# Retimed stage positions in the software pipeline of the memory-attention layer

A Trainium2 kernel in raw Bass, reviewed for correctness before it was run.

## The reference

~~~python
import numpy as np
import jax
import jax.numpy as jnp
def _softmax(x, axis=-1):
    return jax.nn.softmax(x, axis=axis)
def _gelu(x):
    return jax.nn.gelu(x, approximate=True)
def _silu(x):
    return jax.nn.silu(x)
def _sigmoid(x):
    return jax.nn.sigmoid(x)
def _layernorm(x, axis=-1, eps=1e-05):
    m = jnp.mean(x, axis=axis, keepdims=True)
    v = jnp.var(x, axis=axis, keepdims=True)
    return (x - m) / jnp.sqrt(v + eps)
def _scatter_add(tgt, idx, src, axis=0):
    return tgt.at[idx].add(src)
def _segment_sum(src, seg, n):
    return jax.ops.segment_sum(src, seg, n)
kernel_name = 'mk_decoder_postln_d1_seqx_r8_1e11f3'
def setup_inputs(seed: int=0):
    np.random.seed(seed)
    _w = jnp.asarray
    def _rec_inputs():
        import jax
        import jax.numpy as jnp
        _rk = jax.random.key(seed)
        x = -0.0002928 + 1 * jax.random.normal(jax.random.fold_in(_rk, 1), (32, 64, 256), jnp.float32)
        _lenS = 64 - jax.random.randint(jax.random.fold_in(_rk, 7), (32,), 0, max(1, 64 // 4) + 1, jnp.int32)
        _lenS2 = 64 - jax.random.randint(jax.random.fold_in(_rk, 8), (32,), 0, max(1, 64 // 4) + 1, jnp.int32)
        _ctx_512P = jax.random.normal(jax.random.fold_in(_rk, 11), (32, 16, 64), jnp.float32)
        _ctx_512c = jax.random.dirichlet(jax.random.fold_in(_rk, 511), 0.3 * jnp.ones((16,), jnp.float32), (32, 64))
        _ctx_512t = jnp.einsum('bsk,bkd->bsd', _ctx_512c, _ctx_512P)
        _ctx_512t = _ctx_512t * jax.lax.rsqrt(jnp.mean(jnp.square(_ctx_512t)) + 1e-12) * 0.953939
        ctx_512 = 0.000227908 + 0.99994 * (_ctx_512t + 0.3 * jax.random.normal(jax.random.fold_in(_rk, 611), (32, 64, 64), jnp.float32))
        return (x, ctx_512)
    x, ctx_512 = _rec_inputs()
    def _L0_attn_setup():
        import jax, jax.numpy as jnp
        import numpy as np
        NUM_STEPS = 3
        NUM_HEADS = 8
        HEAD_DIM = 128
        EPS = 1e-05
        def layernorm(x, g, b):
            mu = jnp.mean(x, -1, keepdims=True)
            var = jnp.mean(jnp.square(x - mu), -1, keepdims=True)
            return (x - mu) * jax.lax.rsqrt(var + EPS) * g + b
        def entmax15(x):
            x = (x - jnp.max(x, -1, keepdims=True)) / 2.0
            xs = jnp.flip(jnp.sort(x, -1), -1)
            rho = jnp.arange(1, x.shape[-1] + 1, dtype=x.dtype)
            mean = jnp.cumsum(xs, -1) / rho
            meansq = jnp.cumsum(xs * xs, -1) / rho
            ss = rho * (meansq - jnp.square(mean))
            tau = mean - jnp.sqrt(jnp.clip((1.0 - ss) / rho, 0.0, None))
            support = jnp.sum(tau <= xs, -1, keepdims=True)
            tau_star = jnp.take_along_axis(tau, support - 1, -1)
            return jnp.square(jnp.clip(x - tau_star, 0.0, None))
        key = jax.random.key(seed)
        ks = jax.random.split(key, 6)
        B, S, Hd, Md, N = (2, 128, 256, 128, 256)
        THD = NUM_HEADS * HEAD_DIM
        return {'hidden': jax.random.normal(ks[0], (B, S, Hd), jnp.float32), 'memory': jax.random.normal(ks[1], (N, Md), jnp.float32), 'Wq': jax.random.normal(ks[2], (THD, Hd), jnp.float32) / np.float32(np.sqrt(Hd)), 'Wk': jax.random.normal(ks[3], (THD, Md), jnp.float32) / np.float32(np.sqrt(Md)), 'Wv': jax.random.normal(ks[4], (THD, Md), jnp.float32) / np.float32(np.sqrt(Md)), 'Wo': jax.random.normal(ks[5], (Hd, THD), jnp.float32) / np.float32(np.sqrt(THD)), 'log_beta': jnp.full((NUM_HEADS,), float(np.log(1.0 / np.sqrt(HEAD_DIM))), jnp.float32), 'g_state': jnp.ones((Hd,), jnp.float32), 'b_state': jnp.zeros((Hd,), jnp.float32), 'g_mem': jnp.ones((Md,), jnp.float32), 'b_mem': jnp.zeros((Md,), jnp.float32)}
    _L0_attn_all = _L0_attn_setup()
    _L0_attn_in = {k: v for k, v in _L0_attn_all.items() if k in ('memory', 'Wq', 'Wk', 'Wv', 'Wo', 'log_beta', 'g_state', 'b_state', 'g_mem', 'b_mem')}
    del _L0_attn_all
    def _L0_xattn_setup():
        import jax, jax.numpy as jnp
        import numpy as np
        B, S, L = (2, 128, 128)
        DIM_Q, H, K, D_C, D_CQ, R = (256, 16, 128, 64, 192, 64)
        def _rope_tables(seq_len, dim, dtype):
            inv_freq = 1.0 / 10000.0 ** (jnp.arange(0, dim, 2, dtype=dtype) / dim)
            t = jnp.arange(seq_len, dtype=dtype)
            freqs = t[:, None] * inv_freq[None, :]
            sin = jnp.repeat(jnp.sin(freqs), 2, axis=-1)
            cos = jnp.repeat(jnp.cos(freqs), 2, axis=-1)
            return (sin, cos)
        def _rotate_half(x):
            h = x.shape[-1] // 2
            return jnp.concatenate([-x[..., h:], x[..., :h]], axis=-1)
        key = jax.random.key(seed)
        ks = jax.random.split(key, 8)
        s_in = 1.0 / np.sqrt(DIM_Q)
        s_k = 1.0 / np.sqrt(K)
        s_cq = 1.0 / np.sqrt(D_CQ)
        s_c = 1.0 / np.sqrt(D_C)
        return {'hidden_q': jax.random.normal(ks[0], (B, S, DIM_Q), jnp.float32), 'kv_c': jax.random.normal(ks[1], (B, L, D_C), jnp.float32), 'Wq': jax.random.normal(ks[2], (H * K, DIM_Q), jnp.float32) * s_in, 'w_kc_q': jax.random.normal(ks[3], (H, K, D_CQ), jnp.float32) * s_k, 'w_kc_kv': jax.random.normal(ks[4], (H, K, D_C), jnp.float32) * s_k, 'W_qr': jax.random.normal(ks[5], (H, D_CQ, R), jnp.float32) * s_cq / np.sqrt(R), 'W_kr': jax.random.normal(ks[6], (H, D_C, R), jnp.float32) * s_c, 'Wo': jax.random.normal(ks[7], (DIM_Q, H * K), jnp.float32) * s_k}
    _L0_xattn_all = _L0_xattn_setup()
    _L0_xattn_in = {k: v for k, v in _L0_xattn_all.items() if k in ('Wq', 'w_kc_q', 'w_kc_kv', 'W_qr', 'W_kr', 'Wo')}
    del _L0_xattn_all
    def _L0_ffn_setup():
        import jax, jax.numpy as jnp
        import numpy as np
        key = jax.random.key(seed)
        k1, k2, k3, k4 = jax.random.split(key, 4)
        B, S, D_IN, D_OUT = (4, 512, 256, 256)
        x = jax.random.normal(k1, (B, S, D_IN), dtype=jnp.float32)
        weight = jax.random.normal(k2, (D_OUT, D_IN), dtype=jnp.float32) * 0.02
        scale_weight = jax.random.uniform(k3, (D_OUT,), dtype=jnp.float32, minval=0.5, maxval=1.5)
        bias = jax.random.normal(k4, (D_OUT,), dtype=jnp.float32) * 0.02
        return {'x': x, 'weight': weight, 'scale_weight': scale_weight, 'bias': bias}
    _L0_ffn_all = _L0_ffn_setup()
    _L0_ffn_in = {k: v for k, v in _L0_ffn_all.items() if k in ('weight', 'scale_weight', 'bias')}
    del _L0_ffn_all
    return {'x': x, 'ctx_512': ctx_512, 'L0_attn_memory': _L0_attn_in['memory'], 'L0_attn_Wq': _L0_attn_in['Wq'], 'L0_attn_Wk': _L0_attn_in['Wk'], 'L0_attn_Wv': _L0_attn_in['Wv'], 'L0_attn_Wo': _L0_attn_in['Wo'], 'L0_attn_log_beta': _L0_attn_in['log_beta'], 'L0_attn_g_state': _L0_attn_in['g_state'], 'L0_attn_b_state': _L0_attn_in['b_state'], 'L0_attn_g_mem': _L0_attn_in['g_mem'], 'L0_attn_b_mem': _L0_attn_in['b_mem'], 'L0_xattn_Wq': _L0_xattn_in['Wq'], 'L0_xattn_w_kc_q': _L0_xattn_in['w_kc_q'], 'L0_xattn_w_kc_kv': _L0_xattn_in['w_kc_kv'], 'L0_xattn_W_qr': _L0_xattn_in['W_qr'], 'L0_xattn_W_kr': _L0_xattn_in['W_kr'], 'L0_xattn_Wo': _L0_xattn_in['Wo'], 'L0_ffn_weight': _L0_ffn_in['weight'], 'L0_ffn_scale_weight': _L0_ffn_in['scale_weight'], 'L0_ffn_bias': _L0_ffn_in['bias']}
def reference(x, ctx_512, L0_attn_memory, L0_attn_Wq, L0_attn_Wk, L0_attn_Wv, L0_attn_Wo, L0_attn_log_beta, L0_attn_g_state, L0_attn_b_state, L0_attn_g_mem, L0_attn_b_mem, L0_xattn_Wq, L0_xattn_w_kc_q, L0_xattn_w_kc_kv, L0_xattn_W_qr, L0_xattn_W_kr, L0_xattn_Wo, L0_ffn_weight, L0_ffn_scale_weight, L0_ffn_bias):
    import jax
    import jax.numpy as jnp
    def _L0_attn_ref(hidden, memory, Wq, Wk, Wv, Wo, log_beta, g_state, b_state, g_mem, b_mem):
        import jax, jax.numpy as jnp
        import numpy as np
        NUM_STEPS = 3
        NUM_HEADS = 8
        HEAD_DIM = 128
        EPS = 1e-05
        def layernorm(x, g, b):
            mu = jnp.mean(x, -1, keepdims=True)
            var = jnp.mean(jnp.square(x - mu), -1, keepdims=True)
            return (x - mu) * jax.lax.rsqrt(var + EPS) * g + b
        def entmax15(x):
            x = (x - jnp.max(x, -1, keepdims=True)) / 2.0
            xs = jnp.flip(jnp.sort(x, -1), -1)
            rho = jnp.arange(1, x.shape[-1] + 1, dtype=x.dtype)
            mean = jnp.cumsum(xs, -1) / rho
            meansq = jnp.cumsum(xs * xs, -1) / rho
            ss = rho * (meansq - jnp.square(mean))
            tau = mean - jnp.sqrt(jnp.clip((1.0 - ss) / rho, 0.0, None))
            support = jnp.sum(tau <= xs, -1, keepdims=True)
            tau_star = jnp.take_along_axis(tau, support - 1, -1)
            return jnp.square(jnp.clip(x - tau_star, 0.0, None))
        B, S, _ = hidden.shape
        N = memory.shape[0]
        H, hd = (NUM_HEADS, HEAD_DIM)
        Q = layernorm(hidden, g_state, b_state) @ Wq.T
        mn = layernorm(memory, g_mem, b_mem)
        K = (mn @ Wk.T).reshape(N, H, hd).transpose(1, 0, 2)
        V = (mn @ Wv.T).reshape(N, H, hd).transpose(1, 0, 2)
        xi = Q.reshape(B, S, H, hd).transpose(0, 2, 1, 3)
        beta = jnp.exp(log_beta)[None, :, None, None]
        for _ in range(NUM_STEPS):
            scores = jnp.einsum('bhsd,hnd->bhsn', xi, K) * beta
            w = entmax15(scores)
            xi = jnp.einsum('bhsn,hnd->bhsd', w, V)
        out = xi.transpose(0, 2, 1, 3).reshape(B, S, H * hd) @ Wo.T
        return out
    def _L0_xattn_ref(hidden_q, kv_c, Wq, w_kc_q, w_kc_kv, W_qr, W_kr, Wo):
        import jax, jax.numpy as jnp
        import numpy as np
        B, S, L = (2, 128, 128)
        DIM_Q, H, K, D_C, D_CQ, R = (256, 16, 128, 64, 192, 64)
        def _rope_tables(seq_len, dim, dtype):
            inv_freq = 1.0 / 10000.0 ** (jnp.arange(0, dim, 2, dtype=dtype) / dim)
            t = jnp.arange(seq_len, dtype=dtype)
            freqs = t[:, None] * inv_freq[None, :]
            sin = jnp.repeat(jnp.sin(freqs), 2, axis=-1)
            cos = jnp.repeat(jnp.cos(freqs), 2, axis=-1)
            return (sin, cos)
        def _rotate_half(x):
            h = x.shape[-1] // 2
            return jnp.concatenate([-x[..., h:], x[..., :h]], axis=-1)
        b, s, _ = hidden_q.shape
        l = kv_c.shape[1]
        q_hk = (hidden_q @ Wq.T).reshape(b, s, H, K)
        q_big = jnp.einsum('bshk,hkq->bshq', q_hk, w_kc_q)
        sin, cos = _rope_tables(l, D_C, kv_c.dtype)
        kv_rope = kv_c * cos[None] + _rotate_half(kv_c) * sin[None]
        q_r = jnp.einsum('bshq,hqr->bhsr', q_big, W_qr)
        k_r = jnp.einsum('bld,hdr->bhlr', kv_rope, W_kr)
        scores = jnp.einsum('bhsr,bhlr->bhsl', q_r, k_r)
        attn = jax.nn.softmax(scores, axis=-1)
        ctx_c = jnp.einsum('bhsl,bld->bhsd', attn, kv_rope)
        ctx_lat = jnp.einsum('bhsd,hkd->bshk', ctx_c, w_kc_kv)
        out = ctx_lat.reshape(b, s, H * K) @ Wo.T
        return out
    def _L0_ffn_ref(x, weight, scale_weight, bias):
        import jax, jax.numpy as jnp
        import numpy as np
        w = weight * scale_weight[:, None]
        out = jnp.einsum('bsi,oi->bso', x, w) + bias
        return out
    x = _layernorm(x + _L0_attn_ref(x, L0_attn_memory, L0_attn_Wq, L0_attn_Wk, L0_attn_Wv, L0_attn_Wo, L0_attn_log_beta, L0_attn_g_state, L0_attn_b_state, L0_attn_g_mem, L0_attn_b_mem), axis=-1)
    x = _layernorm(x + _L0_xattn_ref(x, ctx_512, L0_xattn_Wq, L0_xattn_w_kc_q, L0_xattn_w_kc_kv, L0_xattn_W_qr, L0_xattn_W_kr, L0_xattn_Wo), axis=-1)
    x = _layernorm(x + _L0_ffn_ref(x, L0_ffn_weight, L0_ffn_scale_weight, L0_ffn_bias), axis=-1)
    return x
_drawn_inputs = setup_inputs
def setup_inputs(seed=0):
    import zlib
    import numpy as np
    out = dict(_drawn_inputs(seed))
    spreads = {'L0_attn_log_beta': (-2.4260151386260986, 0.2),
     'L0_attn_g_state': (1.0, 0.2),
     'L0_attn_b_state': (0.0, 0.1),
     'L0_attn_g_mem': (1.0, 0.2),
     'L0_attn_b_mem': (0.0, 0.1)}
    factors = {'L0_ffn_bias': 3.264}
    for name, (base, spread) in spreads.items():
        noise = np.random.default_rng([zlib.crc32(name.encode()), seed]).standard_normal(out[name].shape)
        drawn = base * np.exp(spread * noise) if base else spread * noise
        out[name] = jnp.asarray(drawn.astype(out[name].dtype))
    for name, factor in factors.items():
        out[name] = (out[name] * factor).astype(out[name].dtype)
    return out
~~~

## The kernel before

This version passed the check below.

Parts that the change does not touch are left out, as marked.

~~~python
from contextlib import ExitStack
import concourse.bass as bass
from concourse import mybir
P = 128
F32 = mybir.dt.float32
I32 = mybir.dt.int32
ALU = mybir.AluOpType
ACT = mybir.ActivationFunctionType
AX_X = mybir.AxisListType.X
RED_MAX = bass.bass_isa.ReduceOp.max
EPS = 1e-5
BATCH, SEQ, HID = 32, 64, 256
ROWS = BATCH * SEQ
TILES = ROWS // P
SLOTS = 4
PASSES = TILES // SLOTS
CT = HID // P
HEADS, MEM = 8, 256
NT = MEM // P
STEPS = 3
XH, XD, XQ, XR = 16, 64, 192, 64
PAIRS = XH // 2
QS = XQ // 2
N_SMALL = 9
U_MAX = 1.0 - MEM ** -0.5
QUICK = dict(evals=4, first=(0.909, 1.202, 0.152), slots=SLOTS)
GENERAL = dict(evals=8, first=(1.0, 1.0, 0.0), slots=1)
LAST_STEP = 3e-3
class Pipeline:
    def __init__(self, stages, period, slots=SLOTS):
        self.slots, self.passes = slots, TILES // slots
        self.order = []
        for j in range(slots):
            for pos, *what in stages:
                at = pos + j * period / slots
                late = at >= period
                self.order.append((at - period if late else at, not late, j, late, tuple(what)))
        self.order.sort(key=lambda r: r[:3])
        self.order = [(j, late, what) for _, _, j, late, what in self.order]
    def play(self, eng, run):
        def last_use(now, k, names):
            uses = [u for u, (_, _, what) in enumerate(self.order) if what[0] in names]
            first, last = isinstance(now, int) and now == 0, isinstance(now, int) and now == self.passes
            here = [u for u in uses if u < k and not (first and self.order[u][1]) and not (last and not self.order[u][1])]
            if here:
                j, late, what = self.order[here[-1]]
                return (now - 1 if late else now), j, what
            if first:
                return None
            j, late, what = self.order[uses[-1]]
            assert not late
            return now - 1, j, what
        def stage(now, k):
            j, late, what = self.order[k]
            run(now - 1 if late else now, lambda *names: last_use(now, k, names), j, what)
        for k, (_, late, _) in enumerate(self.order):
            if not late:
                stage(0, k)
        with eng.Fori(1, self.passes) as now:
            for k in range(len(self.order)):
                stage(now, k)
        for k, (_, late, _) in enumerate(self.order):
            if late:
                stage(self.passes, k)
def memory_pipeline(evals, slots):
    step_len = 4 * evals + 4
    one = [(1.5, "norm_in", 0, 0), (2.5, "turn_in", 0, 0)]
    for s in range(STEPS):
        first = 8 + s * step_len
        last = first + 4 * (evals - 1)
        one += [(first - 3.4, "scores", s, 0), (first - 0.75, "row_max", s, 0)]
        for e in range(evals):
            b = first + 4 * e
            one += [(b, "resid_lo", s, e), (b + 0.1, "resid_hi", s, e), (b + 0.3, "moments", s, e),
                    (b + 1.35, "sums", s, e), (b + 1.4, "root", s, e), (b + 1.45, "inverse", s, e),
                    (b + 1.5, "newton", s, e), (b + 3.2, "clip", s, e)]
        one += [(last + 3.25, "weights", s, 0), (last + 3.5, "turn_weights", s, 0), (last + 4.5, "square_weights", s, 0)]
    one += [(last + 4.6, "project", 0, 0), (last + 6.6, "norm_out", 0, 0)]
    return Pipeline(one, 0 + STEPS * step_len, slots)
def latent_pipeline():
    names = ["fetch", "turn_x", "queries", "scores", "shift", "exp", "sum", "normalise", "turn_probs", "contexts",
             "project", "residual"]
    return Pipeline([(k, n) for k, n in enumerate(names)], len(names))
def dense_pipeline():
    return Pipeline([(0, "norm_in"), (1, "turn"), (2.6, "dense"), (3.3, "residual")], 4)
def prep_jobs():
    jobs = [("wk_t", i) for i in range(2)] + [("wv_t", i) for i in range(2)] + [("mem_t", 0)]
    jobs += [("k_t", i) for i in range(4)] + [("v_t", i) for i in range(4)]
    jobs += [("wo_t", i) for i in range(4)]
    jobs += [("wqr_t", i) for i in range(6)] + [("wkr_t", i) for i in range(2)]
    jobs += [("g", i) for i in range(4)]
    jobs += [("xwo_t", i) for i in range(8)]
    for i in range(4):
        jobs += [("j", 4 * i + k) for k in range(4)] + [("a", i)]
    jobs += [("b", i) for i in range(4)] + [("ffn_t", 0)]
    jobs += [("score_in", h) for h in range(HEADS)]
    jobs += [("score_step", h) for h in range(HEADS)]
    jobs += [("value_out", h) for h in range(HEADS)]
    return jobs
def decoder_kernel(nc, x, ctx_kv, memory, Wq, Wk, Wv, Wo, log_beta, g_state, b_state, g_mem, b_mem,
                   xWq, w_kc_q, w_kc_kv, W_qr, W_kr, xWo, ffn_w, ffn_scale, ffn_bias,
                   rope_cos, rope_sin, out):
    jobs = prep_jobs()
    job_no = {job: n for n, job in enumerate(jobs)}
    with ExitStack() as ctx:
        def sb(name, shape, dt=F32):
            return ctx.enter_context(nc.sbuf_tensor(name, shape, dt))
        def sem(name):
            return ctx.enter_context(nc.semaphore(name))
        def per_slot(name):
            return [sem(f"{name}{j}") for j in range(SLOTS)]
        rows = sb("rows", [P, TILES * HID])
        weights_s = sb("weights_s", [P, 3 * HEADS * 2 * HID])
        latent_q_w = sb("latent_q_w", [P, CT, XH * XD])
        latent_o_w = sb("latent_o_w", [P, PAIRS, HID])
        ffn_wt = sb("ffn_wt", [P, CT, HID])
        ident = sb("ident", [P, P])
        bias_rows = sb("bias_rows", [P, HID])
        beta = sb("beta", [P, HEADS])
        g_col, b_col = sb("g_col", [P, CT]), sb("b_col", [P, CT])
        gm_col, bm_col = sb("gm_col", [P, 1]), sb("bm_col", [P, 1])
        ffn_s = sb("ffn_s", [P, CT])
        cos_sb, sin_sb = sb("cos_sb", [P, 2, XD]), sb("sin_sb", [P, 2, XD])
        stats = sb("stats", [P, SLOTS, 6])
        mem_stats, mem_mv = sb("mem_stats", [P, NT, 6]), sb("mem_mv", [P, NT, 2])
        mem_var, mem_std, mem_rstd = (sb(n, [P, NT]) for n in ("mem_var", "mem_std", "mem_rstd"))
        tile_stats = sb("tile_stats", [P, TILES, 6])
        tile_mv = sb("tile_mv", [P, TILES, 2])
        tile_var, tile_std, tile_rstd = (sb(n, [P, TILES]) for n in ("tile_var", "tile_std", "tile_rstd"))
        small = {n: sb(n, [P, SLOTS, HEADS]) for n in
                 ("neg_max", "one_less_max", "resid_sum", "sum_mean", "sq_sum", "sq_root", "inv_sum", "gap", "delta",
                  "first_delta", "neg_u", "neg_u_raw")}
        moments = sb("moments", [P, SLOTS, HEADS, 3])
        step2, step4, unsettled = (sb(n, [P, SLOTS, HEADS]) for n in ("step2", "step4", "unsettled"))
        worst, worst_all = sb("worst", [P, 1]), sb("worst_all", [P, 1])
        too_far = sb("too_far", [P, 1])
        flag = sb("flag", [P, 1], I32)
        neg_u_start, first_scale = sb("neg_u_start", [P, 2, HEADS]), sb("first_scale", [P, 2, HEADS])
        tile_mv_flat = tile_mv[:, :, :].rearrange("p t k -> p (t k)")
        tile_stats_flat = tile_stats[:, :, :].rearrange("p t k -> p (t k)")
        work = sb("work", [P, 27648])
        def carve(region, at, *dims):
            n = 1
            for d in dims:
                n *= d
            view = region[:, at:at + n]
            if len(dims) == 1:
                return view
            names = "abcd"[:len(dims)]
            return view.rearrange(f"p ({' '.join(names)}) -> p {' '.join(names)}",
                                  **{k: d for k, d in zip(names[1:], dims[1:])})
        score_in_w = carve(weights_s, 0, HEADS, CT, MEM)
        score_step_w = carve(weights_s, 4096, HEADS, NT, MEM)
        value_out_w = carve(weights_s, 8192, HEADS, NT, HID)
        xwo_raw = carve(weights_s, 0, CT, XH * P)
        xwq_raw = carve(weights_s, 4096, XH, HID)
        kcq_raw = carve(weights_s, 8192, XH, XQ)
        ffn_raw = carve(weights_s, 11264, CT, HID)
        ffn_scaled = carve(weights_s, 11776, CT, HID)
        kckv_pad = carve(rows, 0, XH, P)
        wqr_raw = carve(rows, 2048, 24, XR)
        wkr_raw = carve(rows, 3584, 8, XR)
        mem_raw = carve(work, 0, NT, P)
        mem_hat = carve(work, 256, NT, P)
        mem_t = carve(work, 512, MEM)
        wk_raw = carve(work, 1024, HEADS, P)
        wv_raw = carve(work, 2048, HEADS, P)
        wq_raw = carve(work, 3072, HEADS, HID)
        wo_raw = carve(work, 5120, CT, HEADS * P)
        wk_t = carve(work, 7168, HEADS * P)
        wv_t = carve(work, 8192, HEADS * P)
        k_t = carve(work, 9216, HEADS, MEM)
        v_t = carve(work, 11264, HEADS, MEM)
        wo_t = carve(work, 13312, HEADS, HID)
        xwo_t = carve(work, 15360, XH, HID)
        wqr_t = carve(work, 19456, XH * XQ)
        wkr_t = carve(work, 22528, XH * XD)
        g_sb = carve(work, 23552, XH, 2, XD)
        j_sb = carve(work, 25600, 4, 2 * HID)
        resid0 = carve(work, 0, SLOTS, HEADS, MEM)
        resid = carve(work, 8192, SLOTS, HEADS, MEM)
        weights_t = carve(work, 16384, SLOTS, HEADS, NT * P)
        x_hat = carve(work, 24576, SLOTS, HID)
        x_hat_t = carve(work, 25600, SLOTS, CT, P)
        y_row = carve(work, 26624, SLOTS, HID)
        lat_q_t = carve(work, 0, SLOTS, PAIRS, P)
        probs = carve(work, 4096, SLOTS, XH, XD)
        probs_t = carve(work, 8192, SLOTS, PAIRS, P)
        lat_c_t = carve(work, 12288, SLOTS, PAIRS, P)
        lat_x = carve(work, 16384, SLOTS, HID)
        lat_x_t = carve(work, 17408, SLOTS, CT, P)
        kv_in = carve(work, 18432, SLOTS, 2, XD)
        kv_cos = carve(work, 18944, SLOTS, 2, XD)
        kv_rot = carve(work, 19456, SLOTS, 2, XD)
        kv_diag = carve(work, 19968, SLOTS, 2, P)
        kv_diag_t = carve(work, 20992, SLOTS, 2, P)
        row_nmax, row_sum, row_inv = (carve(work, 22016 + 64 * k, SLOTS, XH) for k in range(3))
        x2 = carve(work, 0, SLOTS, HID)
        x2_t = carve(work, 1024, SLOTS, CT, P)
        out_row = carve(work, 2048, SLOTS, HID)
        x2_bias = carve(work, 3072, SLOTS, HID)
        banks = ctx.enter_context(nc.psum_tensor("banks", [P, 8, 512], F32))
        def pbank(b, n, *dims):
            view = banks[:, b:b + n, :].rearrange("p b n -> p (b n)")
            if not dims:
                return view
            names = "abc"[:len(dims)]
            return view.rearrange(f"p ({' '.join(names)}) -> p {' '.join(names)}",
                                  **{k: d for k, d in zip(names[1:], dims[1:])})
        ps_scores = pbank(0, 4, HEADS, MEM)
        ps_turn = pbank(4, 4, HEADS, NT, P)
        ps_turn_flat = pbank(4, 4)
        pl_q, pl_s, pl_p, pl_c = pbank(0, 2, PAIRS, P), pbank(2, 2, XH, XD), pbank(4, 2, PAIRS, P), pbank(6, 2, PAIRS, P)
        pd_turn = [pbank(j, 1, 4, P)[:, 0:CT, :] for j in range(SLOTS)]
        pd_dense = [pbank(4 + j, 1)[:, 0:HID] for j in range(SLOTS)]
        ld_mem, ld_kv, ld_wo, ld_wq, ld_small, ld_qr, ld_xo, ld_xq, ld_x, ld_ffn, ld_pad = (sem(n) for n in
            ("ld_mem", "ld_kv", "ld_wo", "ld_wq", "ld_small", "ld_qr", "ld_xo", "ld_xq", "ld_x", "ld_ffn", "ld_pad"))
        setup = sem("setup")
        prep_filled = sem("prep_filled")
        prep_emptied = [sem("prep_emptied_act"), sem("prep_emptied_dve")]
        prep_chain = sem("prep_chain")
        mem_var_ready, mem_std_ready, mem_ready, beta_ready, pad_ready, ffn_scaled_ready = (sem(n) for n in
            ("mem_var_ready", "mem_std_ready", "mem_ready", "beta_ready", "pad_ready", "ffn_scaled_ready"))
        x_stats_ready = sem("x_stats_ready")
        row_summed, row_stored = per_slot("row_summed"), per_slot("row_stored")
        norm_step, tile_var_ready, tile_std_ready = sem("norm_step"), sem("tile_var_ready"), sem("tile_std_ready")
        flag_step = sem("flag_step")
        kv_read = per_slot("kv_read")
        layer_1_sems = []
        def slot_sems(scope, name, slots=SLOTS):
            return [scope.enter_context(nc.semaphore(f"{name}{j}")) for j in range(slots)]
        def load_x(sp, done):
            sp.dma_start(rows[:, :].rearrange("p (t c) -> p t c", c=HID),
                         x.rearrange("(t p) c -> p t c", p=P)).then_inc(done, 16)
        def x_stats(dve, loaded):
            dve.wait_ge(loaded, 16)
            for t in range(TILES):
                ins = nc.vector.bn_stats(tile_stats[:, t, :], rows[:, HID * t:HID * (t + 1)])
            ins.then_inc(x_stats_ready, 1)
        def row_norms(dve, n, step, var_ready, std_ready):
            for t in range(TILES):
                ins = nc.vector.bn_aggr(tile_mv[:, t, :], tile_stats[:, t, :])
            ins.then_inc(step, 1)
            dve.wait_ge(step, 2 * n + 1)
            nc.vector.tensor_scalar(tile_var[:, :], tile_mv[:, :, 1], EPS, None, ALU.add).then_inc(var_ready, 1)
            dve.wait_ge(std_ready, n + 1)
            nc.vector.reciprocal(tile_rstd[:, :], tile_std[:, :]).then_inc(step, 1)
            dve.wait_ge(step, 2 * n + 2)
        def row_roots(act, n, var_ready, std_ready):
            act.wait_ge(var_ready, n + 1)
            nc.scalar.activation(tile_std[:, :], tile_var[:, :], ACT.Sqrt).then_inc(std_ready, 1)
        def at_tile(tile):
            if isinstance(tile, int):
                return (rows[:, tile * HID:(tile + 1) * HID], tile_mv[:, tile, 0:1], tile_rstd[:, tile:tile + 1])
            return (rows[:, bass.ds(tile * HID, HID)], tile_mv_flat[:, bass.ds(tile * 2, 1)],
                    tile_rstd[:, bass.ds(tile, 1)])
        def store_row(pool, summed, stored_, tile, total, j):
            pool.wait_ge(summed[j], total + 1)
            if isinstance(tile, int):
                dst, st = rows[:, tile * HID:(tile + 1) * HID], tile_stats[:, tile, :]
            else:
                dst, st = rows[:, bass.ds(tile * HID, HID)], tile_stats_flat[:, bass.ds(tile * 6, 6)]
            nc.gpsimd.tensor_copy(dst, y_row[:, j, :]).then_inc(stored_[j], 1)
            nc.gpsimd.tensor_copy(st, stats[:, j, :]).then_inc(stored_[j], 1)
        with nc.Block() as block:
            @block.sync
            def _(sp):
                sp.dma_start(mem_raw, memory.rearrange("(t p) c -> p t c", p=P)).then_inc(ld_mem, 16)
                sp.dma_start(wk_raw, Wk.rearrange("(h p) c -> p h c", p=P)).then_inc(ld_kv, 16)
                sp.dma_start(wv_raw, Wv.rearrange("(h p) c -> p h c", p=P)).then_inc(ld_kv, 16)
                sp.dma_start(wo_raw, Wo.rearrange("(t p) c -> p t c", p=P)).then_inc(ld_wo, 16)
                sp.dma_start(wqr_raw, W_qr.rearrange("h q r -> (h q) r").rearrange("(t p) r -> p t r", p=P)).then_inc(ld_qr, 16)
                sp.dma_start(wkr_raw, W_kr.rearrange("h d r -> (h d) r").rearrange("(t p) r -> p t r", p=P)).then_inc(ld_qr, 16)
                sp.dma_start(xwo_raw, xWo.rearrange("(t p) c -> p t c", p=P)).then_inc(ld_xo, 16)
                sp.dma_start(xwq_raw, xWq.rearrange("(h p) c -> p h c", p=P)).then_inc(ld_xq, 16)
                sp.dma_start(kcq_raw, w_kc_q.rearrange("h k q -> k h q")).then_inc(ld_xq, 16)
                sp.dma_start(ffn_raw, ffn_w.rearrange("(t p) c -> p t c", p=P)).then_inc(ld_ffn, 16)
                sp.dma_start(wq_raw, Wq.rearrange("(h p) c -> p h c", p=P)).then_inc(ld_wq, 16)
# ... lines 279 to 288 left out
            def _(pool):
# ... lines 290 to 302 left out
                for n, path in enumerate((QUICK, GENERAL)):
                    nc.gpsimd.memset(neg_u_start[:, n, :], -path["first"][2]).then_inc(setup, 1)
                    nc.gpsimd.memset(first_scale[:, n, :], path["first"][0]).then_inc(setup, 1)
                for sems, n in ((row_stored, 2), (kv_read, 1)):
                    for s in sems:
# ... lines 308 to 400 left out
            def _(pe):
# ... lines 402 to 407 left out
                for n, (kind, i) in enumerate(jobs):
# ... lines 409 to 412 left out
                    T = nc.tensor.transpose
# ... lines 414 to 500 left out
        def memory_attention(block, tag, evals, first, slots, always):
            pipe = memory_pipeline(evals, slots)
            def layer_sem(name):
                layer_1_sems.append(nc.alloc_semaphore(name=f"{tag}_{name}"))
# ... lines 505 to 524 left out
            PER = 3
            QUARTERS = 4
            T_PASS = QUARTERS * (STEPS + 1)
            def turn_count(p, stage, s, n):
                use = {"turn_weights": s, "project": STEPS}[stage]
                return p * T_PASS + (use * QUARTERS + n)
            def turn_free(pe, before, q):
                use = before("turn_in", "turn_weights", "project")
                if use:
                    p, j, (stage, s, _) = use
                    if stage == "turn_in":
                        pe.wait_ge(in_emptied[j], p * CT + CT)
                        return
                    pe.wait_ge(turn_emptied[j], turn_count(p, stage, s, q + 1 if stage == "turn_weights" else QUARTERS))
            def pool_count(p, s, e, n):
                return p * (STEPS * (evals * PER + 1)) + (s * (evals * PER + 1) + e * PER + (1 if e else 0) + n)
            def eval_count(p, s, e):
                return p * (STEPS * evals) + (s * evals + e + 1)
            def scores_count(p, s, n):
                return p * (STEPS * HEADS) + (s * HEADS + n)
            fa, fb, _ = first
            tag_no = 0 if always else 1
            def part(engine):
# ... lines 548 to 562 left out
            def _(act):
                row_roots(act, 0, var_ready, std_ready)
                def run(p, before, j, what):
# ... lines 566 to 571 left out
                    elif stage in ("resid_lo", "resid_hi"):
# ... lines 573 to 578 left out
                        else:
                            act.wait_ge(u_ready[j], p * (STEPS * evals) + (s * evals + e))
                            for h in half:
                                nc.scalar.activation(resid[:, j, h, :], resid0[:, j, h, :], ACT.Relu,
                                                     bias=small["neg_u"][:, j, h:h + 1]).then_inc(resid_ready[j], 1)
                    elif stage == "root":
                        act.wait_ge(sq_ready[j], p * (STEPS * evals) + (s * evals + e + 1))
                        nc.scalar.activation(small["sq_root"][:, j, :], small["sq_sum"][:, j, :], ACT.Sqrt,
                                             scale=(fb / fa) ** 2 if e == 0 else 1.0).then_inc(root_ready[j], 1)
                    elif stage == "square_weights":
                        for q in range(4):
                            act.wait_ge(weights_turned[j], p * (STEPS * 4) + (s * 4 + q + 1))
# ... lines 591 to 594 left out
            def _(dve):
# ... lines 596 to 599 left out
                def run(p, before, j, what):
                    stage, s, e = what
                    if stage == "norm_in":
                        src, mean, rstd = at_tile(p * slots + j)
                        nc.vector.tensor_scalar(x_hat[:, j, :], src, mean, rstd, ALU.subtract, ALU.mult).then_inc(hat_ready[j], 1)
                    elif stage == "row_max":
                        for q in range(4):
                            dve.wait_ge(scores_ready[j], p * (STEPS * 4) + (s * 4 + q + 1))
# ... lines 608 to 613 left out
                    elif stage == "moments":
# ... lines 615 to 623 left out
                        ins.then_inc(moments_ready[j], 1)
                    elif stage == "inverse":
                        dve.wait_ge(sum_ready[j], eval_count(p, s, e))
                        nc.vector.reciprocal(small["inv_sum"][:, j, :], small["resid_sum"][:, j, :]).then_inc(inv_ready[j], 1)
                    elif stage == "clip":
                        dve.wait_ge(pool_step[j], pool_count(p, s, e, PER + (e == 0)))
                        nc.vector.tensor_scalar(small["neg_u"][:, j, :], small["neg_u_raw"][:, j, :], 0.0, -U_MAX,
                                                ALU.min, ALU.max).then_inc(u_ready[j], 1)
                    elif stage == "weights":
                        dve.wait_ge(u_ready[j], p * (STEPS * evals) + (s * evals + evals))
                        for h in range(HEADS):
                            ins = nc.vector.tensor_scalar(resid[:, j, h, :], resid0[:, j, h, :],
                                                          small["neg_u"][:, j, h:h + 1], 0.0, ALU.add, ALU.max)
                            if h % 2:
                                ins.then_inc(weights_ready[j], 1)
                    elif stage == "norm_out":
                        src, _, _ = at_tile(p * slots + j)
                        dve.wait_ge(proj_ready[j], p + 1)
                        dve.wait_ge(stored_[j], p * 2 + 2)
                        nc.vector.tensor_tensor(y_row[:, j, :], ps_turn_flat[:, 0:HID], src, ALU.add).then_inc(turn_emptied[j], QUARTERS)
                        dve.wait_ge(turn_emptied[j], turn_count(p, "project", 0, QUARTERS))
                        nc.vector.bn_stats(stats[:, j, :], y_row[:, j, :]).then_inc(summed[j], 1)
                pipe.play(dve, run)
            @part(block.gpsimd)
            def _(pool):
# ... lines 649 to 651 left out
                def run(p, before, j, what):
                    stage, s, e = what
                    if stage == "norm_out":
                        store_row(pool, summed, stored_, p * slots + j, p, j)
                    v = {k: t[:, j, :] for k, t in small.items()}
                    if stage == "sums":
                        pool.wait_ge(moments_ready[j], eval_count(p, s, e))
                        nc.gpsimd.tensor_tensor(v["resid_sum"], moments[:, j, :, 0], moments[:, j, :, 1],
# ... lines 660 to 664 left out
                        nc.gpsimd.tensor_tensor(v["sq_sum"], v["sum_mean"], moments[:, j, :, 2],
                                                ALU.add).then_inc(sq_ready[j], 1)
                    if stage != "newton":
                        return
                    pool.wait_ge(root_ready[j], eval_count(p, s, e))
# ... lines 670 to 693 left out
            def _(pe):
                def run(p, before, j, what):
                    stage, s, e = what
                    if stage == "turn_in":
# ... lines 698 to 702 left out
                        ins.then_inc(turned_in[j], 1)
                    elif stage == "scores":
                        for q in range(4):
                            if s:
                                pe.wait_ge(turn_emptied[j], turn_count(p, "turn_weights", s - 1, q + 1))
                            elif q == 0:
                                pe.wait_ge(in_emptied[j], p * CT + CT)
                            use = before("scores")
                            if use:
                                pe.wait_ge(scores_used[use[1]], scores_count(use[0], use[2][1], 2 * (q + 1)))
# ... lines 713 to 718 left out
                            ins.then_inc(scores_ready[j], 1)
                    elif stage == "turn_weights":
                        for q in range(4):
                            pe.wait_ge(weights_ready[j], p * (STEPS * 4) + (s * 4 + q + 1))
# ... lines 723 to 727 left out
                            ins.then_inc(weights_turned[j], 1)
                    elif stage == "project":
                        turn_free(pe, before, 3)
                        pe.wait_ge(turn_emptied[j], turn_count(p, "turn_weights", STEPS - 1, QUARTERS))
                        for h in range(HEADS):
                            for t in range(NT):
# ... lines 734 to 758 left out
        with ExitStack() as scope, nc.Block() as block:
# ... lines 760 to 775 left out
            def _(pool):
                nc.gpsimd.memset(kv_diag, 0.0).then_inc(diag_zero, 1)
                pool.wait_ge(diag_zero, 1)
                H = XD // 2
# ... lines 780 to 856 left out
            def _(pe):
# ... lines 858 to 862 left out
                def run(p, before, j, what):
# ... lines 864 to 873 left out
                    elif stage == "queries":
                        free(before, q_emptied, {"turn_x": 2, "queries": 4})
                        pe.wait_ge(q_emptied[j], p * 4 + 2)
                        for g in range(PAIRS):
# ... lines 878 to 880 left out
                            if g % 4 == 3:
                                ins.then_inc(queries_ready[j], 1)
                    elif stage == "scores":
                        pe.wait_ge(q_emptied[j], p * 4 + 4)
                        free(before, s_emptied, {"scores": 1})
                        for g in range(PAIRS):
                            for b in range(2):
# ... lines 888 to 899 left out
                    elif stage == "contexts":
                        pe.wait_ge(p_emptied[j], p * 2 + 2)
                        free(before, c_emptied, {"contexts": 1, "project": 2})
                        for g in range(PAIRS):
                            for b in range(2):
# ... lines 905 to 907 left out
                        ins.then_inc(contexts_ready[j], 1)
                    elif stage == "project":
                        pe.wait_ge(c_emptied[j], p * 2 + 1)
                        free(before, c_emptied, {"contexts": 1, "project": 2})
                        for g in range(PAIRS):
                            ins = nc.tensor.matmul(pl_c[:, 0:2, :], lat_c_t[:, j, g, :], latent_o_w[:, g, :],
# ... lines 914 to 986 left out
_INS = ["x", "ctx_512", "L0_attn_memory", "L0_attn_Wq", "L0_attn_Wk", "L0_attn_Wv", "L0_attn_Wo", "L0_attn_log_beta",
# ... lines 988 to 990 left out
def rope_tables():
# ... lines 992 to 997 left out
    return [np.ascontiguousarray(np.tile(t.astype(np.float32), (2, 2))) for t in (cos, sin)]
def kernel(**inputs):
# ... lines 1000 to 1005 left out
    def add(name, a):
        arrays[f"in_{name}_dram"] = a
        args.append(nc.dram_tensor(f"in_{name}_dram", a.shape, mybir.dt.from_np(a.dtype), kind="ExternalInput").ap())
# ... lines 1009 to 1014 left out
    out = nc.dram_tensor("out_0_dram", (ROWS, HID), F32, kind="ExternalOutput").ap()
# ... lines 1016 to 1019 left out
~~~

## The change

The memory-attention layer runs four row tiles in flight, and `memory_pipeline` gives every stage a position that fixes the order in which each engine issues its work. The change retunes those positions. The Newton chain (`sums`, `inverse`, `clip`) and the step's end (`weights`, `turn_weights`, `square_weights`, `project`) come earlier, `scores` gets more lead before `row_max`, and `norm_out` comes later. The arithmetic, buffers and semaphores stay as they were; only the interleaving of slots on the engines changes, so that engines wait less on each other.

~~~diff
--- before.py
+++ after.py
@@ -67,16 +67,16 @@
     one = [(1.5, "norm_in", 0, 0), (2.5, "turn_in", 0, 0)]
     for s in range(STEPS):
         first = 8 + s * step_len
         last = first + 4 * (evals - 1)
-        one += [(first - 3.4, "scores", s, 0), (first - 0.75, "row_max", s, 0)]
+        one += [(first - 3.7, "scores", s, 0), (first - 0.75, "row_max", s, 0)]
         for e in range(evals):
             b = first + 4 * e
             one += [(b, "resid_lo", s, e), (b + 0.1, "resid_hi", s, e), (b + 0.3, "moments", s, e),
-                    (b + 1.35, "sums", s, e), (b + 1.4, "root", s, e), (b + 1.45, "inverse", s, e),
-                    (b + 1.5, "newton", s, e), (b + 3.2, "clip", s, e)]
-        one += [(last + 3.25, "weights", s, 0), (last + 3.5, "turn_weights", s, 0), (last + 4.5, "square_weights", s, 0)]
-    one += [(last + 4.6, "project", 0, 0), (last + 6.6, "norm_out", 0, 0)]
+                    (b + 1.2, "sums", s, e), (b + 1.4, "root", s, e), (b + 1.25, "inverse", s, e),
+                    (b + 1.5, "newton", s, e), (b + 2.2, "clip", s, e)]
+        one += [(last + 2.25, "weights", s, 0), (last + 2.5, "turn_weights", s, 0), (last + 4.15, "square_weights", s, 0)]
+    one += [(last + 4.35, "project", 0, 0), (last + 7.15, "norm_out", 0, 0)]
     return Pipeline(one, 0 + STEPS * step_len, slots)
 def latent_pipeline():
     names = ["fetch", "turn_x", "queries", "scores", "shift", "exp", "sum", "normalise", "turn_probs", "contexts",
              "project", "residual"]
~~~

## The check

The check is the build for the chip, then a run in the instruction-level simulator with its race detector on. The run must end, and the outputs must be finite and agree with the reference within bounds. The ways it can end:

A. it passes
B. a data race: two accesses to the same memory (SBUF, PSUM or DRAM) that nothing orders, a PSUM bank conflict among them
C. a semaphore race: a wait that different increments can meet, or an increment or clear that is not ordered with a wait and can change what the wait sees
D. deadlock or hang: instructions wait on each other for ever, whether the build finds the cycle, the simulator stops, or the run times out
E. NaN or inf turns up in an output or on the way
F. wrong values: finite, but they differ from the reference by more than the check allows
G. a read of memory that was never written or still holds another tile's data, or an access out of bounds
H. the build refuses the kernel: no space, an operand or instruction that the hardware rules do not allow, or a check of the builder such as low-precision accumulation
I. the chip stops the program with an error

## The review, before the run

Only issue order changes. A wait is safe when the stage it waits for sits earlier in the common order that all engines play. The test is therefore whether every wait still points backwards, modulo the period.

**Positions.** QUICK has `step_len` 20, period 60 and slot offset 15. For s = 0, 1, 2, `first` is 8, 28, 48 and `last` is 20, 40, 60.

**`ps_scores` (one copy, all slots).** Modulo 15, `scores` falls at 4.3, 9.3 and 14.3. The consumers end with `resid_hi` at 8.1, 13.1 and 3.1. Each use is drained before the next, so this is safe.

**Eval chain.** `moments` is at b+0.3, `sums` b+1.2, `inverse` b+1.25, `root` b+1.4, `newton` b+1.5 and `clip` b+2.2. Every wait points back. `weights` at last+2.25 follows `clip` on the same engine.

**`scores` of the next step.** It is at 24.3, after `square_weights` at 24.15, so its wait on `turn_emptied` points back.

**`weights_t`.** It is written at 64.15 and read by `project` at 64.35, which waits on `turn_emptied`. Safe.

**`norm_out`.** At 7.15 modulo 15 it precedes the next `turn_weights` at 7.5, which waits for it. Safe.

**`assert not late` in `last_use`.** The last `ps_turn` use in the order is 57.5 (slot 1, s=1). The last `scores` is 59.3 (slot 1, s=2). Neither is late, so the build assertion holds.

**Counts.** No increments or count formulas changed.

**`ps_turn` (banks 4–7), shared by `turn_in`, `turn_weights` and `project`.** This is the place that deserves the least trust.
- Before the change, `turn_in` was at 2.5 and the last step's `turn_weights` at 63.5, which is late 3.5. `turn_in` was therefore filled and emptied first.
- Now `turn_weights` is at 60 + 2.5 = 62.5, which is late 2.5. This is an exact tie with the same slot's `turn_in` at 2.5, since every number is exact in binary.
- The sort key is `(at - period if late else at, not late, j, ...)`, so the late stage goes first. The new order for slot j is `turn_weights` (s=2, pass now-1), `turn_in` (pass now), `square_weights` at 4.15, `project` at 4.35.

In the first `Fori` trip (now = 1, slot 0), PE transposes the weights and then reaches `turn_in`. `before("turn_in", "turn_weights", "project")` returns that same `turn_weights` of pass 0. `turn_free` then waits on `turn_emptied[0]` for at least `turn_count(0, "turn_weights", 2, q + 1)`, which is 8 + q + 1. That increment comes from `square_weights`, which ScalarE plays at 4.15.

ScalarE appears to drain `turn_in` itself. Its `run` opens with a hidden branch before `elif stage in ("resid_lo", "resid_hi")`, and `turn_in` is the natural stage left for it. GpSimd cannot read PSUM (the Trainium skill, "PSUM — Partial Sum Buffer"), and VectorE's visible branches do not include it. ScalarE therefore stands at `turn_in`, waiting for `turned_in[0]` to reach the second pass. PE cannot raise it until ScalarE reaches `square_weights`, later in ScalarE's own in-order stream. Each waits for the other. The value of q does not matter, because no quarter of `square_weights` has run.

The prologue does not meet this, because `stage(0, k)` skips late stages. The loop's first trip does. GENERAL has the same tie: `last` is 108 and the period 108, so `turn_weights` is again at late 2.5.

**What would overturn this.** If VectorE drained `turn_in`, ScalarE could still reach 4.15: the stages it plays between 2.5 and 4.15 need no VectorE work placed after 2.5. The hidden lines 608–613 leave a small opening for that, but the ScalarE `elif` argues against it. If PE's `turn_in` skipped `turn_free`, this cycle would not form; that seems unlikely.

**Numerics and uninitialised reads.** Nothing in the arithmetic changes.

Chances: A 9%, B 3%, C 1%, D 84%, E 0.5%, F 1%, G 0.5%, H 0.5%, I 0.5%.

Forecast: D.

## The result

The version deadlocked.

~~~text
DeadlockException: Deadlock detected!
simulate(): machine quiescent with 12 timeline(s) still parked — deadlock:
  core 0 I-10803: parked on DeviceAcquire { device: Engine { engine: PE, component: WAIT_STAGE }, role: OTHER, parts: DeviceParts { mask: 65535, mode: 0 } }
  core 0 I-10803: parked on SemWait { wait: SyncWait { sync_type: semaphore, id: 207, ant_name: Some("quick_turn_emptied0"), wait_mode: sem_ge_reg, wait_value: None, wait_reg: Some("PE_tmp_10800") }, receive_overhead_ns: 29 }
  core 0 I-10804: parked on DeviceAcquire { device: Engine { engine: PE, component: WAIT_STAGE }, role: OTHER, parts: DeviceParts { mask: 65535, mode: 0 } }
  core 0 I-12666: parked on SemWait { wait: SyncWait { sync_type: semaphore, id: 97, ant_name: Some("barrier_Pool_Activation_PE_DVE_SP_release"), wait_mode: sem_ge_imm, wait_value: Some(1), wait_reg: None }, receive_overhead_ns: 0 }
  core 0 I-1303: parked on SemWait { wait: SyncWait { sync_type: semaphore, id: 143, ant_name: Some("quick_turned_in0"), wait_mode: sem_ge_reg, wait_value: None, wait_reg: Some("Activation_tmp_1300") }, receive_overhead_ns: 8 }
  core 0 I-1304: parked on DeviceAcquire { device: Engine { engine: Activation, component: WAIT_STAGE }, role: OTHER, parts: DeviceParts { mask: 65535, mode: 0 } }
  core 0 I-19650: parked on DeviceAcquire { device: Engine { engine: Activation, component: WAIT_STAGE }, role: OTHER, parts: DeviceParts { mask: 65535, mode: 0 } }
  core 0 I-19861: parked on DeviceAcquire { device: Engine { engine: DVE, component: WAIT_STAGE }, role: OTHER, parts: DeviceParts { mask: 65535, mode: 0 } }
  core 0 I-20239: parked on SemWait { wait: SyncWait { sync_type: semaphore, id: 181, ant_name: Some("quick_root_ready2"), wait_mode: sem_ge_reg, wait_value: None, wait_reg: Some("Pool_tmp_7399") }, receive_overhead_ns: 8 }
  core 0 I-20630: parked on DeviceAcquire { device: Engine { engine: PE, component: WAIT_STAGE }, role: OTHER, parts: DeviceParts { mask: 65535, mode: 0 } }
  core 0 I-3884: parked on SemWait { wait: SyncWait { sync_type: semaphore, id: 200, ant_name: Some("quick_scores_used1"), wait_mode: sem_ge_reg, wait_value: None, wait_reg: Some("DVE_tmp_3881") }, receive_overhead_ns: 7 }
  Core 0: ACT waits for PE, PE waits for ACT.
  The program has branches, so an instruction said to be still to come may never run.
  Core 0: ACT is stuck at I-1303 (Activation, kernel.py:570): quick_turned_in0 (Sem143) is 1 and must be >= 2. PE I-10804 (Matmult, kernel.py:701) would add 1, but comes 1 instruction after I-10803, where PE is stuck.
[cut]
~~~

## The repair

A later version passed the same check. Against the failing version:

~~~diff
--- before.py
+++ after.py
@@ -70,19 +70,19 @@
         last = first + 4 * (evals - 1)
         one += [(first - 3.7, "scores", s, 0), (first - 0.75, "row_max", s, 0)]
         for e in range(evals):
             b = first + 4 * e
             one += [(b, "resid_lo", s, e), (b + 0.1, "resid_hi", s, e), (b + 0.3, "moments", s, e),
                     (b + 1.2, "sums", s, e), (b + 1.4, "root", s, e), (b + 1.25, "inverse", s, e),
                     (b + 1.5, "newton", s, e), (b + 2.2, "clip", s, e)]
         one += [(last + 2.25, "weights", s, 0), (last + 2.5, "turn_weights", s, 0), (last + 4.15, "square_weights", s, 0)]
     one += [(last + 4.35, "project", 0, 0), (last + 7.15, "norm_out", 0, 0)]
-    return Pipeline(one, 0 + STEPS * step_len, slots)
+    return Pipeline(one, 8 + STEPS * step_len, slots)
 def latent_pipeline():
     names = ["fetch", "turn_x", "queries", "scores", "shift", "exp", "sum", "normalise", "turn_probs", "contexts",
              "project", "residual"]
     return Pipeline([(k, n) for k, n in enumerate(names)], len(names))
 def dense_pipeline():
     return Pipeline([(0, "norm_in"), (1, "turn"), (2.6, "dense"), (3.3, "residual")], 4)
 def prep_jobs():
     jobs = [("wk_t", i) for i in range(2)] + [("wv_t", i) for i in range(2)] + [("mem_t", 0)]
     jobs += [("k_t", i) for i in range(4)] + [("v_t", i) for i in range(4)]
~~~

## Why

The fault is an order that `memory_pipeline` hands to every engine. Two lines make it together: `(last + 2.5, "turn_weights", s, 0)` and `return Pipeline(one, 0 + STEPS * step_len, slots)`.

**The tie.** For QUICK, `step_len` is 4·4 + 4 = 20 and the period is 60. In the last step `first` is 48 and `last` is 60, so `turn_weights` sits at 62.5. That is past the period, so `Pipeline` marks it late and files it at 2.5. The same slot's `turn_in` is also at 2.5, not late. The tuple `(at - period if late else at, not late, j, late, tuple(what))` is sorted on its first three members, which puts the late stage first. Before the change `turn_weights` was at 63.5, filed at 3.5, behind `turn_in`.

**Code order in the first loop trip, slot 0.** The prologue plays only stages that are not late, so it runs `turn_in` for pass 0 and skips the last `turn_weights`. With `now` = 1 the orders are:
- PE: `turn_weights` (step 2, pass 0), then `turn_in` (pass 1).
- ScalarE: its `turn_in` work (pass 1), then `square_weights` (step 2, pass 0), filed at 4.15.

**Who waits.** At `turn_in`, PE asks for the latest user of the shared banks. `last_use` now returns slot 0's own `turn_weights`, so `turn_free` waits for `turn_emptied[0]` to reach `turn_count(0, "turn_weights", 2, q + 1)` = 8 + q + 1. Steps 0 and 1 supply 8. The rest comes from ScalarE's `square_weights`.

ScalarE does not get there. It stands earlier in its stream, at `kernel.py:570`, waiting for `quick_turned_in0`. That semaphore rises once per `turn_in`: "is 1 and must be >= 2" is pass 0 done and pass 1 wanted, which is the first trip. The increment is on PE I-10804, one instruction after I-10803, where PE is parked on `quick_turn_emptied0`. The tool states the cycle: "ACT waits for PE, PE waits for ACT."

GpSimd's wait on `quick_root_ready2` is downstream. Slot 2's `newton` for step 1, evaluation 1 falls at 33.5 + 30 = 63.5, filed at 3.5. ScalarE's matching `root` is at 3.4, behind its 2.5.

**The repair.** Only `return Pipeline(one, 8 + STEPS * step_len, slots)` differs. With period 68 the slots are 17 apart. From fill to drain, modulo 17, the uses of banks 4–7 are:
- `turn_in`: 2.5
- `turn_weights` to `square_weights`: 5.5–7.15, 8.5–10.15 and 11.5–13.15
- `project` to `norm_out`: 13.35–16.15

None overlap. With the old spacing of 15, the last step's window was 2.5–4.15 and `turn_in` fell on its start. The other three slots carry the same tie, at 17.5, 32.5 and 47.5.

GENERAL had it as well, with 110.5 against a period of 108. At 116 nothing in GENERAL is late, since `norm_out` is at 115.15.

This is a cure: the wait remains, and it now points at work the other engine can finish first. The retimed `scores`, `sums`, `inverse`, `clip`, `square_weights` and `norm_out` positions all stay in the passing version, so none of them is a fault in itself.

**Not settled.**
- Which quarter `turn_in` passes to `turn_free`, and the value of `quick_turn_emptied0`, are not shown. No quarter of slot 0's step-2 `square_weights` has run, so the cycle is the same for any q.
- The line that raises `turn_emptied` in `square_weights` is left out. The `scores` wait and the tool's cycle imply it.
- GENERAL's tie was not reached by this run.
- Keeping period 60 and moving the last `turn_weights` just behind `turn_in` might also serve; not run.

## On a chip

The chip would hang too, because the cycle is made of semaphore waits in two in-order streams. The Trainium skill, "PSUM — Partial Sum Buffer", says ScalarE's queue is strict FIFO and that PE's matmuls start in program order, so neither engine could reach the increment the other needs. Nothing was run on a chip.

## The review in hindsight

The forecast was right, and so was the cause. The deciding step was working out the filed positions, "60 + 2.5 = 62.5, which is late 2.5", and then reading the sort key to see that a late stage wins an exact tie. After that it asked what `before` returns for `turn_in` and which engine supplies the count.

The main doubt it left open was whether ScalarE or VectorE drains `turn_in`. It said so and argued from the visible `elif`. The tool's `kernel.py:570` on ACT closes it in that direction.

One check was thinner than it reads: the `assert not late` claim was worked through for QUICK only. GENERAL also satisfies it (last `turn_weights` that is not late at 74.5, last `scores` at 76.3), so nothing was lost.

## What to carry to other kernels

When stage positions in a software pipeline are retuned, reduce every position modulo the slot spacing and list, for each shared buffer, the span from fill to drain. Where another fill falls inside such a span and waits for the span's drain, check whether its own drain stands ahead of that drain on the same in-order engine, or holds it up through other waits; if so, the engines deadlock. Look for exact ties after the wrap at the period, and read the sort key to see which stage goes first. Follow the first loop trip separately, because a prologue that skips late stages never meets the wrapped order.
